# A change to a kernel

A Trainium2 kernel in raw Bass. Each change is traced through the code before it is run; then its result is given, and at the end why.

## The inputs

From the reference program:

~~~python
kernel_name = 'mk_adj_resnorm_d2_adj_r2_2b12ed'
_drawn_inputs = setup_inputs
def setup_inputs(seed: int=0):
    np.random.seed(seed)
    _w = jnp.asarray
    def _rec_inputs():
        import jax
        import jax.numpy as jnp
        _gk = jax.random.key(seed)
        x = -0.000929 + 1 * jax.random.normal(jax.random.fold_in(_gk, 1), (2048, 128), jnp.float32)
        _w = (1.0 + jnp.arange(2048, dtype=jnp.float32)) ** (-0.5)
        _w = _w / _w.mean()
        _pij = jnp.clip(0.000976562 * _w[:, None] * _w[None, :], 0.0, 1.0)
        _a = jax.random.uniform(jax.random.fold_in(_gk, 2), (2048, 2048)) < _pij
        _a = jnp.logical_or(_a, jnp.eye(2048, dtype=bool))
        _af = _a.astype(jnp.float32)
        _af = _af * jax.random.uniform(jax.random.fold_in(_gk, 3), (2048, 2048), jnp.float32, 0.05, 1)
        adj = _af
        return (x, adj)
    x, adj = _rec_inputs()
    def _L0_gnn_setup():
        import jax, jax.numpy as jnp
        import numpy as np
        N = 4096
        D = 128
        key = jax.random.key(seed)
        kx, ka, kw1, kw2 = jax.random.split(key, 4)
        x = jax.random.normal(kx, (N, D), dtype=jnp.float32)
        A = jax.random.uniform(ka, (N, N), dtype=jnp.float32)
        s = 0.05
        W1 = jax.random.normal(kw1, (D, D), dtype=jnp.float32) * s
        b1 = jnp.zeros((D,), dtype=jnp.float32)
        W2 = jax.random.normal(kw2, (D, D), dtype=jnp.float32) * s
        b2 = jnp.zeros((D,), dtype=jnp.float32)
        return {'x': x, 'A': A, 'W1': W1, 'b1': b1, 'W2': W2, 'b2': b2}
    _L0_gnn_all = _L0_gnn_setup()
    _L0_gnn_in = {k: v for k, v in _L0_gnn_all.items() if k in ('W1', 'b1', 'W2', 'b2')}
    del _L0_gnn_all
    def _L1_gnn_setup():
        import jax, jax.numpy as jnp
        import numpy as np
        N = 4096
        F_IN = 128
        FILTERS = 128
        EDGE_PROB = 0.004
        key = jax.random.key(seed)
        k_x, k_a, k_w1, k_w2, k_w3 = jax.random.split(key, 5)
        x = jax.random.normal(k_x, (N, F_IN), dtype=jnp.float32)
        A = (jax.random.uniform(k_a, (N, N)) < EDGE_PROB).astype(jnp.float32)
        scale = 1.0 / np.sqrt(F_IN)
        W1 = jax.random.normal(k_w1, (F_IN, FILTERS), dtype=jnp.float32) * scale
        W2 = jax.random.normal(k_w2, (F_IN, FILTERS), dtype=jnp.float32) * scale
        W3 = jax.random.normal(k_w3, (F_IN, FILTERS), dtype=jnp.float32) * scale
        return {'x': x, 'A': A, 'W1': W1, 'W2': W2, 'W3': W3}
    _L1_gnn_all = _L1_gnn_setup()
    _L1_gnn_in = {k: v for k, v in _L1_gnn_all.items() if k in ('W1', 'W2', 'W3')}
    del _L1_gnn_all
    return {'x': x, 'adj': adj, 'L0_gnn_W1': _L0_gnn_in['W1'], 'L0_gnn_b1': _L0_gnn_in['b1'], 'L0_gnn_W2': _L0_gnn_in['W2'], 'L0_gnn_b2': _L0_gnn_in['b2'], 'L1_gnn_W1': _L1_gnn_in['W1'], 'L1_gnn_W2': _L1_gnn_in['W2'], 'L1_gnn_W3': _L1_gnn_in['W3']}
def setup_inputs(seed=0):
    import zlib
    import numpy as np
    out = dict(_drawn_inputs(seed))
    spreads = {'L0_gnn_b1': (0.0, 0.1), 'L0_gnn_b2': (0.0, 0.1)}
    factors = {}
    for name, (base, spread) in spreads.items():
        noise = np.random.default_rng([zlib.crc32(name.encode()), seed]).standard_normal(out[name].shape)
        drawn = base * np.exp(spread * noise) if base else spread * noise
        out[name] = jnp.asarray(drawn.astype(out[name].dtype))
    for name, factor in factors.items():
        out[name] = (out[name] * factor).astype(out[name].dtype)
    return out
~~~

## The kernel

This version passes the check below.

~~~python
from contextlib import ExitStack
import concourse.bass as bass
from concourse import mybir
P = 128
N = 2048
D = 128
TILES = N // P
CHUNK = 512
CHUNKS = N // CHUNK
TPC = CHUNK // P
GROUPS = 4
STREAMED = TILES // GROUPS - 1
BLOCKS = GROUPS * STREAMED
RING = 4
HOPS = 5
NORMED = (1, 4)
HALVES = 2
EPS = 1e-5
WIDE = TILES
LIFTS = {2: 0, 3: 1}
X_GROUPS = ((0, 4), (4, 8), (8, 12), (12, 16))
X_SPLIT = (0, 0, 1, 3)
LEAD = 2
WARM = 7
IN_FLIGHT = 16
F32 = mybir.dt.float32
F32R = mybir.dt.float32r
ALU = mybir.AluOpType
ACT = mybir.ActivationFunctionType
W2, B1, B2 = 0, D, D + 1
V3 = B2 + 1
PARAMS = V3 + D
BLOCK = 32
STRIPS = P // BLOCK
BY_BLOCKS = {(2, 0): 17, (2, 1): 18, (2, 2): 16, (4, 0): 15}
POSTS_AFTER = {(4, 1): 10, (4, 2): 5, **BY_BLOCKS}
def streamed(k):
    return k % (STREAMED + 1) != STREAMED
ALL = range(TILES)
TURNS = {2: [(0, range(0, 8)), (1, range(0, 8)), (0, range(8, 12)), (1, range(8, 12)), (0, range(12, 16)),
             (1, range(12, 16)), (2, ALL), (3, ALL)]}
WIDE_AFTER = {(2, 0): 9, (2, 1): 11}
def tile_order(hop):
    return [(hop, c, k) for c, tiles in TURNS.get(hop, [(c, ALL) for c in range(CHUNKS)]) for k in tiles]
def first_of(hop, c):
    return next(k for _, chunk, k in tile_order(hop) if chunk == c)
def all_steps():
    order = [step for hop in range(HOPS) for step in tile_order(hop)]
    after = {order.index((hop, c, TILES - 1)) + WIDE_AFTER.get((hop, c), 5): (hop, c, WIDE)
             for hop in LIFTS for c in range(CHUNKS)}
    steps = []
    for at, step in enumerate(order):
        steps.append(step)
        if at in after:
            steps.append(after[at])
    return steps
STEPS = all_steps()
def end_of(hop, c):
    return STEPS.index((hop, c, TILES - 1)) + 1
def post_step(hop, c):
    return end_of(hop, c) + POSTS_AFTER.get((hop, c), 4)
BEFORE = [0]
for _, _, _k in STEPS:
    BEFORE.append(BEFORE[-1] + streamed(_k))
ITEMS = BEFORE[-1]
CLOSE = {"stats": (1, 3), "moments": (2, 4), "shift": (4, 6), "apply": (5, 6, 7, 8), "high": 9, "low": 10}
LATE = {"stats": (1, 4), "moments": (2, 5), "shift": (4, 7), "apply": (5, 6, 8, 9), "high": 10, "low": 12}
WIDELY = {"stats": (2, 6), "moments": (4, 8), "shift": (6, 10), "apply": (7, 8, 11, 12), "high": 13, "low": 15}
OVERHANG = 12
LIFT_STEP = (1, 2, 0)
def evacuations(n):
    return [(hop, c) for hop in range(HOPS) for c in range(CHUNKS)
            if (hop, c) != (HOPS - 1, CHUNKS - 1) and BEFORE[end_of(hop, c)] + RING == n]
def norm_plan(hop, c):
    return LATE if (hop, c) == (1, 3) else CLOSE if hop == HOPS - 1 else WIDELY
def norms(n, part, at=None):
    return [(hop, c) for later in range(OVERHANG + RING) for hop, c in posts(n, later) if hop in NORMED
            and later == (norm_plan(hop, c)[part] if at is None else norm_plan(hop, c)[part][at])]
def posts(n, later):
    return [(hop, c) for hop in range(HOPS) for c in range(CHUNKS)
            if (hop, c) != (HOPS - 1, CHUNKS - 1) and BEFORE[post_step(hop, c)] + RING + later == n]
def graph_layers(nc: bass.Bass, a_t, lead_in, x_rows, params, lifts, scratch, out_rows):
    with ExitStack() as ctx:
        place = [1152]
        def sb(name, shape, dt=F32):
            at = place[0]
            size = 4
            for n in shape[1:]:
                size *= n
            place[0] += (size + 31) // 32 * 32
            return nc.alloc_sbuf_tensor_at(name, shape, dt, offset=at)
        def psum(name, shape, dt=F32):
            return ctx.enter_context(nc.psum_tensor(name, shape, dt))
        def sem(name):
            return ctx.enter_context(nc.semaphore(name))
        adj = sb("adj", [P, CHUNKS, BLOCKS, CHUNK])
        lead_blocks = range(BLOCKS - 5, BLOCKS)
        lead = nc.alloc_sbuf_tensor_at("lead", [P, 1 + TILES, D], F32, offset=place[0] - len(lead_blocks) * CHUNK * 4)
        resident_high = sb("resident_high", [P, CHUNKS, GROUPS, CHUNK], F32R)
        resident_raw = nc.alloc_sbuf_tensor_at("resident_raw", [P, CHUNKS, GROUPS, CHUNK], F32, offset=place[0])
        resident_low = sb("resident_low", [P, CHUNKS, GROUPS, CHUNK], F32R)
        ring_high = sb("ring_high", [P, RING, CHUNK], F32R)
        ring_low = sb("ring_low", [P, RING, CHUNK], F32R)
        turned_blocks = nc.alloc_sbuf_tensor_at("turned_blocks", [P, 2, TILES, D], F32, offset=place[0])
        operand_high = sb("operand_high", [P, 2, TILES, D], F32R)
        turned_rows = nc.alloc_sbuf_tensor_at("turned_rows", [P, 2, TILES, D], F32, offset=place[0])
        operand_low = sb("operand_low", [P, 2, TILES, D], F32R)
        nodes = sb("nodes", [P, TILES, D])
        chunk_t = sb("chunk_t", [P, CHUNK])
        par = sb("par", [P, PARAMS])
        lift_high = sb("lift_high", [P, len(LIFTS), D], F32R)
        lift_raw = nc.alloc_sbuf_tensor_at("lift_raw", [P, len(LIFTS), D], F32, offset=place[0])
        lift_low = sb("lift_low", [P, len(LIFTS), D], F32R)
        ident = sb("ident", [P, P])
        stats = sb("stats", [P, TPC, 6])
        moments = sb("moments", [P, TPC, 2])
        variance = sb("variance", [P, TPC])
        exponent = sb("exponent", [P, TPC])
        rstd = sb("rstd", [P, TPC])
        shift = sb("shift", [P, TPC])
        filters = psum("filters", [P, CHUNKS, CHUNK])
        pair = psum("pair", [P, 2, CHUNK])
        turned = psum("turned", [P, TPC, D])
        weighted = psum("weighted", [P, TPC, D])
        adj_in = [[sem(f"adj_in{c}_{n}") for n in range(BLOCKS)] for c in range(CHUNKS)]
        resident_in = [[sem(f"resident_in{c}_{j}") for j in range(GROUPS)] for c in range(CHUNKS)]
        lead_first = sem("lead_first")
        lead_sems = [sem(f"lead_in{g}") for g in range(len(X_GROUPS))]
        first_multiplied = sem("first_multiplied")
        x_in = sem("x_in")
        layer_0_in = sem("layer_0_in")
        lifts_in = sem("lifts_in")
        layer_1_in = sem("layer_1_in")
        warm_ready = sem("warm_ready")
        ident_zero = sem("ident_zero")
        ident_ready = sem("ident_ready")
        high_ready = sem("high_ready")
        low_ready = sem("low_ready")
        high_used = sem("high_used")
        low_used = sem("low_used")
        resident_high_ready = sem("resident_high_ready")
        resident_low_ready = sem("resident_low_ready")
        lift_high_ready = sem("lift_high_ready")
        lift_low_ready = sem("lift_low_ready")
        chunk_summed = sem("chunk_summed")
        chunk_evacuated = sem("chunk_evacuated")
        post_multiplied = sem("post_multiplied")
        blocks_turned = sem("blocks_turned")
        blocks_stored = [sem(f"blocks_stored{n}") for n in range(len(BY_BLOCKS))]
        rows_in = [sem(f"rows_in{n}") for n in range(len(BY_BLOCKS))]
        operand_high_ready = sem("operand_high_ready")
        operand_low_ready = sem("operand_low_ready")
        residual_added = sem("residual_added")
        stats_ready = sem("stats_ready")
        moments_ready = sem("moments_ready")
        variance_ready = sem("variance_ready")
        exponent_ready = sem("exponent_ready")
        rstd_ready = sem("rstd_ready")
        shift_ready = sem("shift_ready")
        normalised = sem("normalised")
        last_normalised = sem("last_normalised")
        out_stored = sem("out_stored")
        block = ctx.enter_context(nc.Block())
        half_tiles = TPC // HALVES
        halves = [slice(h * half_tiles, (h + 1) * half_tiles) for h in range(HALVES)]
        whole_groups = len(NORMED) * CHUNKS - 1
        def sums_of(hop, c):
            if hop in (0, 1, 4):
                return filters[:, c, :]
            if hop == 2:
                return filters[:, 3, :] if c == 2 else pair[:, c % 3, :]
            return pair[:, (c + 1) % 2, :]
        def operands(hop, c):
            return len(X_GROUPS) + hop * CHUNKS + c + 1
        def visited(hop, c):
            return hop * CHUNKS + c + 1 - sum(chunk <= (hop, c) for chunk in BY_BLOCKS)
        def by_blocks(hop, c):
            return sum(chunk <= (hop, c) for chunk in BY_BLOCKS)
        def residuals(hop, c):
            return NORMED.index(hop) * CHUNKS + c + 1
        def last_tiles(half):
            return slice(TILES - TPC + half * half_tiles, TILES - TPC + (half + 1) * half_tiles)
        last_banks = [weighted[:, 0, :], weighted[:, 1, :], turned[:, 0, :], pair[:, 0, 0:D]]
        def half_of(hop, c, half):
            return (residuals(hop, c) - 1) * HALVES + half
        def arrival(c, k):
            j, i = k // (STREAMED + 1), k % (STREAMED + 1)
            if i == STREAMED:
                return resident_in[c][j]
            return adj_in[c][j * STREAMED + i]
        def residents(c, k):
            order = tile_order(0)
            return sum(not streamed(tile) for _, _, tile in order[:order.index((0, c, k)) + 1])
        def product_of(g):
            if g < 2:
                return pair[:, g, :].rearrange("p (t d) -> p t d", d=D)
            return (turned if g == 2 else weighted)[:]
        @block.sync
        def _(sp):
            def load(c, k):
                j, i = k // (STREAMED + 1), k % (STREAMED + 1)
                if i == STREAMED:
                    sp.dma_start(resident_raw[:, c, j, :], a_t[c, :, k, :]).then_inc(arrival(c, k), 16)
                else:
                    sp.dma_start(adj[:, c, j * STREAMED + i, :], a_t[c, :, k, :]).then_inc(arrival(c, k), 16)
            for g, (first, last) in enumerate(X_GROUPS):
                part = slice(1 + (first or LEAD), 1 + last)
                sp.dma_start(lead[:, part, :], lead_in[:, part, :]).then_inc(lead_sems[g], 16)
            tiles = [(c, k) for hop, c, k in tile_order(0)]
            for n, (c, k) in enumerate(tiles):
                if n == 20:
                    sp.dma_start(par[:, W2:V3], params[:, W2:V3]).then_inc(layer_0_in, 16)
                if n >= IN_FLIGHT:
                    sp.wait_ge(arrival(*tiles[n - IN_FLIGHT]), 16)
                if c == CHUNKS - 1 and k // (STREAMED + 1) * STREAMED + k % (STREAMED + 1) == lead_blocks[0]:
                    sp.wait_ge(first_multiplied, len(X_GROUPS))
                load(c, k)
            sp.dma_start(nodes[:], x_rows[:]).then_inc(x_in, 16)
            sp.dma_start(lift_raw[:], lifts[:]).then_inc(lifts_in, 16)
            sp.dma_start(par[:, V3:], params[:, V3:]).then_inc(layer_1_in, 16)
            def store_blocks(hop, c):
                n = by_blocks(hop, c) - 1
                sp.wait_ge(blocks_turned, n + 1)
                sp.dma_start(scratch[n], turned_blocks[:, (hop + 1) % 2, c * TPC:(c + 1) * TPC, :]
                             ).then_inc(blocks_stored[n], 16)
            def load_rows(hop, c):
                n = by_blocks(hop, c) - 1
                tiles = slice(c * TPC, (c + 1) * TPC)
                sp.wait_ge(blocks_stored[n], 16)
                for j in range(STRIPS):
                    strip = scratch[n][:, :, j * BLOCK:(j + 1) * BLOCK].rearrange("(i a) t b -> a t i b", a=BLOCK)
                    rows = turned_rows[j * BLOCK:(j + 1) * BLOCK, (hop + 1) % 2, tiles, :].rearrange(
                        "a t (i b) -> a t i b", b=BLOCK)
                    sp.dma_start(rows, strip).then_inc(rows_in[n], 16)
            store_blocks(2, 0)
            store_blocks(2, 1)
            load_rows(2, 0)
            load_rows(2, 1)
            store_blocks(2, 2)
            load_rows(2, 2)
            store_blocks(4, 0)
            load_rows(4, 0)
            for c in range(CHUNKS - 1):
                tiles = slice(c * TPC, (c + 1) * TPC)
                sp.wait_ge(normalised, (CHUNKS + c + 1) * TPC)
                sp.dma_start(out_rows[:, tiles, :], nodes[:, tiles, :]).then_inc(out_stored, 16)
            sp.wait_ge(last_normalised, half_tiles)
            sp.dma_start(out_rows[:, last_tiles(0), :], nodes[:, last_tiles(0), :]).then_inc(out_stored, 16)
            sp.wait_ge(out_stored, 16 * (CHUNKS - 1 + HALVES))
        @block.gpsimd
        def _(pool):
            nc.gpsimd.memset(ident[:], 0.0).then_inc(ident_zero, 1)
            pool.wait_ge(ident_zero, 1)
            nc.gpsimd.affine_select(out=ident[:], in_=ident[:], compare_op=ALU.not_equal, fill=1.0, base=0,
                                    pattern=[[-1, P]], channel_multiplier=1).then_inc(ident_ready, 1)
            nc.gpsimd.memset(exponent[:], -0.5).then_inc(exponent_ready, 1)
            pool.wait_ge(exponent_ready, 1)
            for m in range(whole_groups * HALVES):
                n, half = m // HALVES, m % HALVES
                part = halves[half]
                if n:
                    pool.wait_ge(normalised, (n - 1) * TPC + (half + 1) * half_tiles)
                pool.wait_ge(variance_ready, m + 1)
                nc.gpsimd.tensor_tensor(rstd[:, part], variance[:, part], exponent[:, part], ALU.pow
                                        ).then_inc(rstd_ready, 1)
            pool.wait_ge(normalised, whole_groups * TPC)
            for half, part in enumerate(halves):
                pool.wait_ge(variance_ready, whole_groups * HALVES + half + 1)
                nc.gpsimd.tensor_tensor(rstd[:, part], variance[:, part], exponent[:, part], ALU.pow
                                        ).then_inc(rstd_ready, 1)
        @block.tensor
        def _(pe):
            def first_products(g):
                first, last = X_GROUPS[g]
                for t in range(first, last):
                    if t == 0:
                        pe.wait_ge(lead_first, 16)
                    if t == (first or LEAD):
                        pe.wait_ge(lead_sems[g], 16)
                    done = nc.tensor.matmul(product_of(g)[:, t - first, :], lead[:, 1 + t, :], lead[:, 0, :],
                                            start=True, stop=True)
                done.then_inc(first_multiplied, 1)
            def bank_free(hop, c):
                if hop == 0 and c == 0:
                    pe.wait_ge(operand_low_ready, len(X_GROUPS))
                elif hop in (0, 3) and c > 0:
                    pe.wait_ge(operand_low_ready, operands(hop, c - 1))
                elif hop == 1 and c > 0:
                    pe.wait_ge(residual_added, residuals(hop, c - 1))
                elif (hop, c) == (2, 3):
                    pe.wait_ge(residual_added, CHUNKS)
                elif hop == 4 and c > 1:
                    pe.wait_ge(residual_added, residuals(hop, c - 1))
            def post(hop, c):
                pe.wait_ge(chunk_evacuated, hop * CHUNKS + c + 1)
                if (hop, c) == (1, 0):
                    pe.wait_ge(ident_ready, 1)
                elif (hop, c) == (3, 0):
                    pe.wait_ge(layer_1_in, 16)
                elif (hop, c) == (0, 0):
                    pe.wait_ge(layer_0_in, 16)
                bank_free(hop, c)
                for t in range(TPC):
                    tile = chunk_t[:, t * P:(t + 1) * P]
                    if hop in (0, 3):
                        w = V3 if hop else W2
                        last = nc.tensor.matmul(weighted[:, t, :], tile, par[:, w:w + D], start=True, stop=True)
                    else:
                        last = nc.tensor.transpose(turned[:, t, :], tile, ident[:])
                last.then_inc(post_multiplied, 1)
            def tile_products(hop, c, k, n):
                j, i = k // (STREAMED + 1), k % (STREAMED + 1)
                if k == WIDE:
                    bank = filters[:, c, :]
                    y_high, y_low = lift_high[:, LIFTS[hop], :], lift_low[:, LIFTS[hop], :]
                    first, last = hop == 2, False
                    if (hop, c) == (2, 0):
                        pe.wait_ge(lift_low_ready, 1)
                else:
                    bank = sums_of(hop, c)
                    y_high, y_low = operand_high[:, hop % 2, k, :], operand_low[:, hop % 2, k, :]
                    first, last = k == first_of(hop, c) and hop != 4, k == TILES - 1
                if i < STREAMED:
                    a_high, a_low = ring_high[:, n % RING, :], ring_low[:, n % RING, :]
                    pe.wait_ge(high_ready, n + 1)
                else:
                    a_high, a_low = resident_high[:, c, j, :], resident_low[:, c, j, :]
                    if hop == 0:
                        pe.wait_ge(resident_high_ready, residents(c, k))
                nc.tensor.matmul(bank, y_low, a_high, start=first, stop=False)
                used = nc.tensor.matmul(bank, y_high, a_high, start=False, stop=False)
                if i < STREAMED:
                    used.then_inc(high_used, 1)
                    pe.wait_ge(low_ready, n + 1)
                elif hop == 0:
                    pe.wait_ge(resident_low_ready, residents(c, k))
                used = nc.tensor.matmul(bank, y_high, a_low, start=False, stop=last)
                if i < STREAMED:
                    used.then_inc(low_used, 1)
                if k == TILES - 1:
                    used.then_inc(chunk_summed, 1)
            def warm():
                nc.tensor.matmul(filters[:, 1, 0:P], chunk_t[:, 0:P], chunk_t[:, 0:P], start=True, stop=True)
            pe.wait_ge(warm_ready, 1)
            for _ in range(WARM):
                warm()
            for g in range(len(X_GROUPS)):
                first_products(g)
            n = 0
            known = [0] * HOPS
            for at, (hop, c, k) in enumerate(STEPS):
                for h in range(HOPS):
                    for chunk in range(CHUNKS):
                        if (h, chunk) != (HOPS - 1, CHUNKS - 1) and (h, chunk) not in BY_BLOCKS and post_step(h, chunk) == at:
                            post(h, chunk)
                if hop == 0 and c == 0:
                    for g, (first, _) in enumerate(X_GROUPS):
                        if first == k:
                            pe.wait_ge(operand_low_ready, g + 1)
                elif k != WIDE and k // TPC >= known[hop]:
                    known[hop] = k // TPC + 1
                    pe.wait_ge(operand_low_ready, operands(hop - 1, k // TPC))
                tile_products(hop, c, k, n)
                n += streamed(k)
            pe.wait_ge(residual_added, residuals(HOPS - 1, CHUNKS - 2))
            def add_sums(t):
                return nc.tensor.matmul(last_banks[t], chunk_t[:, t * P:(t + 1) * P], ident[:], start=False, stop=t > 0)
            first_half = nodes[:, last_tiles(0), :]
            nc.tensor.matmul(weighted[:, 0:half_tiles, :], ident[:], first_half, start=True, stop=False)
            nc.tensor.matmul(last_banks[2], ident[:], nodes[:, TILES - 2, :], start=True, stop=False)
            pe.wait_ge(chunk_evacuated, HOPS * CHUNKS)
            add_sums(0)
            add_sums(1).then_inc(post_multiplied, 1)
            nc.tensor.matmul(last_banks[3], ident[:], nodes[:, TILES - 1, :], start=True, stop=False)
            pe.wait_ge(chunk_evacuated, HOPS * CHUNKS + 1)
            add_sums(2)
            add_sums(3).then_inc(post_multiplied, 1)
        @block.scalar
        def _(act):
            def evacuate(hop, c):
                act.wait_ge(chunk_summed, hop * CHUNKS + c + 1)
                before = (hop, c - 1) if c else (hop - 1, CHUNKS - 1)
                if before in BY_BLOCKS:
                    act.wait_ge(blocks_turned, by_blocks(*before))
                elif hop or c:
                    act.wait_ge(post_multiplied, visited(*before))
                if hop < 2:
                    if (hop, c) == (0, 0):
                        act.wait_ge(layer_0_in, 16)
                    b = B2 if hop else B1
                    nc.scalar.activation(chunk_t[:], sums_of(hop, c), ACT.Relu, bias=par[:, b:b + 1]
                                         ).then_inc(chunk_evacuated, 1)
                elif hop < 4:
                    nc.scalar.activation(chunk_t[:], sums_of(hop, c), ACT.Copy).then_inc(chunk_evacuated, 1)
                else:
                    nc.scalar.activation(chunk_t[:], sums_of(hop, c), ACT.Copy, scale=1.0 / 3.0
                                         ).then_inc(chunk_evacuated, 1)
            def operand_tiles(hop, c):
                part = slice(c * TPC, (c + 1) * TPC)
                if hop == 1:
                    act.wait_ge(normalised, (c + 1) * TPC)
                    source = nodes[:, part, :]
                elif (hop, c) in BY_BLOCKS:
                    act.wait_ge(rows_in[by_blocks(hop, c) - 1], 16 * STRIPS)
                    source = turned_rows[:, (hop + 1) % 2, part, :]
                else:
                    act.wait_ge(post_multiplied, visited(hop, c))
                    source = turned[:] if hop == 2 else weighted[:]
                nc.scalar.activation(operand_high[:, (hop + 1) % 2, part, :], source, ACT.Copy
                                     ).then_inc(operand_high_ready, 1)
            def x_tiles(g):
                first, last = X_GROUPS[g]
                act.wait_ge(first_multiplied, g + 1)
                nc.scalar.activation(operand_high[:, 0, first:last, :], product_of(g), ACT.Copy
                                     ).then_inc(operand_high_ready, 1)
            def norm_apply(hop, c, t):
                tile = nodes[:, c * TPC + t, :]
                if t % half_tiles == 0:
                    act.wait_ge(shift_ready, half_of(hop, c, t // half_tiles) + 1)
                nc.scalar.activation(tile, tile, ACT.Identity, bias=shift[:, t:t + 1], scale=rstd[:, t:t + 1]
                                     ).then_inc(normalised, 1)
            def visits(n):
                for hop, c in evacuations(n):
                    evacuate(hop, c)
                for hop, c in posts(n, 0):
                    if hop in (0, 2, 3):
                        operand_tiles(hop, c)
                for t in range(TPC):
                    for hop, c in norms(n, "apply", t):
                        norm_apply(hop, c, t)
                for hop, c in norms(n, "high"):
                    if hop == 1:
                        operand_tiles(hop, c)
            first = slice(0, 1 + LEAD)
            act.dma_start(lead[:, first, :], lead_in[:, first, :]).then_inc(lead_first, 16)
            n = 0
            for at, (hop, c, k) in enumerate(STEPS):
                j, i = k // (STREAMED + 1), k % (STREAMED + 1)
                for g, step in enumerate(X_SPLIT):
                    if at == step:
                        x_tiles(g)
                if (hop, c, k) == LIFT_STEP:
                    act.wait_ge(lifts_in, 16)
                    nc.scalar.activation(lift_high[:], lift_raw[:], ACT.Copy).then_inc(lift_high_ready, 1)
                if i < STREAMED:
                    visits(n)
                    if n >= RING:
                        act.wait_ge(high_used, n - RING + 1)
                        act.wait_ge(low_ready, n - RING + 1)
                    if k == WIDE:
                        act.wait_ge(chunk_summed, hop * CHUNKS + c + 1)
                        source = sums_of(hop, c)
                    else:
                        if hop == 0:
                            act.wait_ge(arrival(c, k), 16)
                        source = adj[:, c, j * STREAMED + i, :]
                    nc.scalar.activation(ring_high[:, n % RING, :], source, ACT.Copy).then_inc(high_ready, 1)
                    n += 1
                elif hop == 0:
                    act.wait_ge(arrival(c, k), 16)
                    nc.scalar.activation(resident_high[:, c, j, :], resident_raw[:, c, j, :], ACT.Copy
                                         ).then_inc(resident_high_ready, 1)
            for n in range(ITEMS, ITEMS + OVERHANG):
                visits(n)
            act.wait_ge(chunk_summed, HOPS * CHUNKS)
            act.wait_ge(post_multiplied, visited(HOPS - 1, CHUNKS - 2))
            for half in range(HALVES):
                part = slice(half * half_tiles * P, (half + 1) * half_tiles * P)
                nc.scalar.activation(chunk_t[:, part], filters[:, CHUNKS - 1, part], ACT.Copy, scale=1.0 / 3.0
                                     ).then_inc(chunk_evacuated, 1)
            act.wait_ge(last_normalised, TPC)
            act.dma_start(out_rows[:, last_tiles(1), :], nodes[:, last_tiles(1), :]).then_inc(out_stored, 16)
        @block.vector
        def _(dve):
            def turn_blocks(hop, c):
                blocks = turned_blocks[:, (hop + 1) % 2, c * TPC:(c + 1) * TPC, :].rearrange("p t d -> p (t d)")
                dve.wait_ge(chunk_evacuated, hop * CHUNKS + c + 1)
                nc.vector.transpose(blocks, chunk_t[:]).then_inc(blocks_turned, 1)
            def residual(hop, c):
                group = nodes[:, c * TPC:(c + 1) * TPC, :]
                if (hop, c) in BY_BLOCKS:
                    dve.wait_ge(rows_in[by_blocks(hop, c) - 1], 16 * STRIPS)
                    source = turned_rows[:, (hop + 1) % 2, c * TPC:(c + 1) * TPC, :]
                else:
                    dve.wait_ge(post_multiplied, visited(hop, c))
                    source = turned[:]
                if (hop, c) == (1, 0):
                    dve.wait_ge(x_in, 16)
                elif (hop, c) == (4, 0):
                    dve.wait_ge(normalised, CHUNKS * TPC)
                nc.vector.tensor_tensor(group, source, group, ALU.add).then_inc(residual_added, 1)
            def norm_stats(hop, c, half, rows):
                for t in range(half_tiles):
                    last = nc.vector.bn_stats(stats[:, half * half_tiles + t, :], rows[t])
                last.then_inc(stats_ready, 1)
            def norm_moments(hop, c, half):
                m = half_of(hop, c, half)
                part = halves[half]
                dve.wait_ge(stats_ready, m + 1)
                if m >= HALVES:
                    dve.wait_ge(shift_ready, m - HALVES + 1)
                for t in range(half_tiles):
                    t += half * half_tiles
                    last = nc.vector.bn_aggr(moments[:, t, :], stats[:, t, :])
                last.then_inc(moments_ready, 1)
                dve.wait_ge(moments_ready, m + 1)
                nc.vector.tensor_scalar(variance[:, part], moments[:, part, 1], EPS, None, ALU.add
                                        ).then_inc(variance_ready, 1)
            def norm_shift(hop, c, half):
                m = half_of(hop, c, half)
                part = halves[half]
                dve.wait_ge(rstd_ready, m + 1)
                if m >= HALVES:
                    dve.wait_ge(normalised, (m // HALVES - 1) * TPC + (half + 1) * half_tiles)
                nc.vector.scalar_tensor_tensor(shift[:, part], moments[:, part, 0], -1.0, rstd[:, part],
                                               ALU.mult, ALU.mult).then_inc(shift_ready, 1)
            def operand_tiles(hop, c):
                part = slice(c * TPC, (c + 1) * TPC)
                dve.wait_ge(operand_high_ready, operands(hop, c))
                high, low = operand_high[:, (hop + 1) % 2, part, :], operand_low[:, (hop + 1) % 2, part, :]
                source = {1: nodes[:, part, :], 2: turned[:]}.get(hop, weighted[:])
                if hop == 2 and (hop, c) in BY_BLOCKS:
                    source = turned_rows[:, (hop + 1) % 2, part, :]
                nc.vector.tensor_tensor(low, source, high.bitcast(F32), ALU.subtract).then_inc(operand_low_ready, 1)
            def x_tiles(g):
                first, last = X_GROUPS[g]
                dve.wait_ge(operand_high_ready, g + 1)
                nc.vector.tensor_tensor(operand_low[:, 0, first:last, :], product_of(g),
                                        operand_high[:, 0, first:last, :].bitcast(F32), ALU.subtract
                                        ).then_inc(operand_low_ready, 1)
            def visits(n):
                for hop, c in evacuations(n - 1):
                    if (hop, c) in BY_BLOCKS:
                        turn_blocks(hop, c)
                for hop, c in posts(n, 0):
                    if hop in NORMED:
                        residual(hop, c)
                for hop, c in posts(n, 1):
                    if hop in (0, 2, 3):
                        operand_tiles(hop, c)
                for half in range(HALVES):
                    for hop, c in norms(n, "stats", half):
                        first = c * TPC + half * half_tiles
                        dve.wait_ge(residual_added, residuals(hop, c))
                        norm_stats(hop, c, half, [nodes[:, first + t, :] for t in range(half_tiles)])
                    for hop, c in norms(n, "moments", half):
                        norm_moments(hop, c, half)
                    for hop, c in norms(n, "shift", half):
                        norm_shift(hop, c, half)
                for hop, c in norms(n, "low"):
                    if hop == 1:
                        operand_tiles(hop, c)
            nc.vector.memset(chunk_t[:, 0:P], 0.0).then_inc(warm_ready, 1)
            n = 0
            for at, (hop, c, k) in enumerate(STEPS):
                j, i = k // (STREAMED + 1), k % (STREAMED + 1)
                for g, step in enumerate(X_SPLIT):
                    if at == step:
                        x_tiles(g)
                if (hop, c, k) == LIFT_STEP:
                    dve.wait_ge(lift_high_ready, 1)
                    nc.vector.tensor_tensor(lift_low[:], lift_raw[:], lift_high[:].bitcast(F32), ALU.subtract
                                            ).then_inc(lift_low_ready, 1)
                if i < STREAMED:
                    visits(n)
                    if n >= RING:
                        dve.wait_ge(low_used, n - RING + 1)
                    dve.wait_ge(high_ready, n + 1)
                    source = sums_of(hop, c) if k == WIDE else adj[:, c, j * STREAMED + i, :]
                    nc.vector.tensor_tensor(ring_low[:, n % RING, :], source, ring_high[:, n % RING, :].bitcast(F32),
                                            ALU.subtract).then_inc(low_ready, 1)
                    n += 1
                elif hop == 0:
                    dve.wait_ge(resident_high_ready, residents(c, k))
                    nc.vector.tensor_tensor(resident_low[:, c, j, :], resident_raw[:, c, j, :],
                                            resident_high[:, c, j, :].bitcast(F32), ALU.subtract
                                            ).then_inc(resident_low_ready, 1)
            for n in range(ITEMS, ITEMS + OVERHANG):
                visits(n)
            hop, c = HOPS - 1, CHUNKS - 1
            for half in range(HALVES):
                dve.wait_ge(post_multiplied, visited(HOPS - 1, CHUNKS - 2) + half + 1)
                norm_stats(hop, c, half, last_banks[halves[half]])
                norm_moments(hop, c, half)
            for t in range(TPC):
                if t % half_tiles == 0:
                    dve.wait_ge(rstd_ready, whole_groups * HALVES + t // half_tiles + 1)
                nc.vector.tensor_scalar(nodes[:, TILES - TPC + t, :], last_banks[t],
                                        moments[:, t, 0:1], rstd[:, t:t + 1], ALU.subtract, ALU.mult
                                        ).then_inc(last_normalised, 1)
def kernel(x, adj, L0_gnn_W1, L0_gnn_b1, L0_gnn_W2, L0_gnn_b2, L1_gnn_W1, L1_gnn_W2, L1_gnn_W3):
    import numpy as np
    import concourse.bacc as bacc
    from concourse.bass_utils import run_bass_kernel_spmd
    x, adj = np.asarray(x), np.asarray(adj)
    arrays = {
        "a_t": adj.reshape(CHUNKS, CHUNK, TILES, P).transpose(0, 3, 2, 1),
        "lead_in": np.concatenate([np.asarray(L0_gnn_W1)[:, None, :], x.T.reshape(D, TILES, P)], axis=1),
        "x_rows": x.reshape(TILES, P, D).transpose(1, 0, 2),
        "params": np.concatenate([np.asarray(L0_gnn_W2), np.asarray(L0_gnn_b1)[:, None],
                                  np.asarray(L0_gnn_b2)[:, None], np.asarray(L1_gnn_W3)], axis=1),
        "lifts": np.stack([np.asarray(L1_gnn_W1), np.asarray(L1_gnn_W2)], axis=1),
    }
    arrays = {name: np.ascontiguousarray(a) for name, a in arrays.items()}
    nc = bacc.Bacc("TRN2", target_bir_lowering=False, num_devices=1, dynamic_dma_scratch_size=1024)
    ins = [nc.dram_tensor(name, a.shape, F32, kind="ExternalInput").ap() for name, a in arrays.items()]
    out_rows = nc.dram_tensor("out_rows", (P, TILES, D), F32, kind="ExternalOutput").ap()
    scratch = nc.dram_tensor("scratch", (len(BY_BLOCKS), P, TPC, D), F32, kind="Internal").ap()
    graph_layers(nc, *ins, scratch, out_rows)
    r = run_bass_kernel_spmd(nc, [arrays], core_ids=[0])
    return np.asarray(r.results[0]["out_rows"]).transpose(1, 0, 2).reshape(N, D)
~~~

## The check

Each version is built for the chip and then run in the instruction-level simulator with its race detector on. The run must end, and the outputs must be finite and agree with the reference within bounds. A version can fail by a data race, a semaphore race, a deadlock, NaN or inf, wrong values, a read of memory that it has not written, or a refusal by the build. The simulator fills memory that was never written with NaN and refuses most reads of bytes that still belong to an earlier tile.

## Change 1, to the kernel above

~~~diff
--- before.py
+++ after.py
@@ -32,14 +32,15 @@
 PARAMS = V3 + D
 BLOCK = 32
 STRIPS = P // BLOCK
-BY_BLOCKS = {(2, 0): 17, (2, 1): 18, (2, 2): 16, (4, 0): 15}
-POSTS_AFTER = {(4, 1): 10, (4, 2): 5, **BY_BLOCKS}
+BY_BLOCKS = {(2, 0): 17, (2, 1): 18, (2, 2): 16, (2, 3): 17, (4, 0): 14}
+POSTS_AFTER = {(4, 1): 9, **BY_BLOCKS}
 def streamed(k):
     return k % (STREAMED + 1) != STREAMED
 ALL = range(TILES)
 TURNS = {2: [(0, range(0, 8)), (1, range(0, 8)), (0, range(8, 12)), (1, range(8, 12)), (0, range(12, 16)),
-             (1, range(12, 16)), (2, ALL), (3, ALL)]}
-WIDE_AFTER = {(2, 0): 9, (2, 1): 11}
+             (1, range(12, 16)), (2, ALL), (3, ALL)],
+         3: [(0, range(0, 12)), (1, range(0, 12)), (0, range(12, 16)), (1, range(12, 16)), (2, ALL), (3, ALL)]}
+WIDE_AFTER = {(2, 0): 9, (2, 1): 11, (3, 0): 4}
 def tile_order(hop):
     return [(hop, c, k) for c, tiles in TURNS.get(hop, [(c, ALL) for c in range(CHUNKS)]) for k in tiles]
 def first_of(hop, c):
@@ -238,6 +239,8 @@
             load_rows(2, 1)
             store_blocks(2, 2)
             load_rows(2, 2)
+            store_blocks(2, 3)
+            load_rows(2, 3)
             store_blocks(4, 0)
             load_rows(4, 0)
             for c in range(CHUNKS - 1):
~~~

### Trace

1. The diff, in order.
 - `BY_BLOCKS` gains (2,3): 17 and (4,0) goes 15→14. This sizes `blocks_stored`, `rows_in` and `scratch` at 5 and shifts `visited`.
 - `POSTS_AFTER`: (4,1) 10→9, and (4,2) falls to the default 4.
 - `TURNS[3]`: chunks 0 and 1 of hop 3 interleave, using `pair[:,1]` and `pair[:,0]`.
 - `WIDE_AFTER[(3,0)]` = 4.
 - sync: `store_blocks(2, 3)`, `load_rows(2, 3)`.

2. Counts. `visited(3,0)` = 13-4 = 9: PE posts are four for hop 0, four for hop 1, none for hop 2, then (3,0). `visited(3,3)` = 12, `visited(4,1)` = 13, `visited(4,2)` = 14, and the final waits are 15 and 16. `store_blocks(4,0)` has n=4 and waits `blocks_turned` 5. The counts agree.

3. Who writes the (2,3) rows? `turn_blocks(2,3)` waits `chunk_evacuated` 12 and writes buffer 1, tiles 12–15, of `turned_blocks`. The store waits `blocks_turned` 4, `load_rows` waits `blocks_stored[3]`, and ScalarE waits `rows_in[3]` at 64 before overwriting the `operand_high` alias. VectorE then takes `turned_rows` through `if hop == 2 and (hop, c) in BY_BLOCKS` and subtracts at identical addresses. Hop 1, the last reader of buffer 1, ended earlier. Closed.

4. Does that stall? Let e = `end_of(2,3)`. The (2,3) post visit is item `BEFORE[e+17]+4`. PE first needs tiles 12–15 at step e+25 (24 tiles plus WIDE(2,3)). By then ScalarE may run four items beyond `BEFORE[e+25]`, so both operand visits are reachable. SP needs nothing from that PE wait. No cycle.

5. Is `pair[:,0]` free when (3,1) starts? It held (2,3). WIDE(2,3) follows tile 4 of (3,0) and is item `BEFORE[e]+4`, the item whose ScalarE visit first evacuates (2,3). PE waits that item's `high_ready` and `low_ready`. VectorE's later turn waits `chunk_evacuated` 12, and PE waits later `low_ready` values before step e+13. Ordered. The two interleaved groups lie in different banks, so each `start` clears only its own.

6. Is `pair[:,1]` free for (3,2)? Let E = `end_of(3,0)`, B = `BEFORE[E]`. Steps E..E+3 are (3,1,12..15), items B..B+2; E+4 is WIDE(3,0), item B+3. At E+4 `post(3,0)` waits `chunk_evacuated` 13, then WIDE waits both ready semaphores for B+3. (3,2,0) starts at E+5, after both readers. Closed.

7. Does that post deadlock? ScalarE evacuates in `visits(B+4)`, after item B+3, whose waits are `high_used` B, `low_ready` B and `chunk_summed` 13. All are met before PE's E+4. `post(3,1)` at E+8 needs the evacuation in `visits(B+7)` and `operand_low_ready` for (3,0), produced in VectorE `visits(B+8)`. PE has then used B+7 items, so VectorE's item B+7 can run. No cycle.

8. Do two readers meet in one bank? For WIDE(3,0), ScalarE reads `pair[:,1]` into `ring_high` (item B+3) and directly afterwards evacuates the same bank in `visits(B+4)`. VectorE's subtraction for B+3 starts on that same `high_ready`. The evacuation waits only `chunk_summed` and `blocks_turned`, so the two reads are unordered. Every older WIDE comes at or after its evacuation visit. The Trainium skill's PSUM page counts ScalarE and VectorE reads of one bank and quadrant as a collision on silicon. Values cannot alter by ordinary read/read semantics; whether the check flags two reads is not shown. This stays open.

9. Removed `post(2,3)` took its `turned` wait for `residual_added` 4. The next writer of `turned` is `post(4,1)`. PE's hop 2 wait on `operands(1,3)` follows VectorE's residual (1,3), whose result its statistics awaited. Covered.

10. Hop 4 visits, with B0 = `BEFORE[end_of(4,0)]`: posts at B0+15, B0+23 and B0+31, eight apart, ending at B0+39, below B0+48. `post(4,2)` at four steps needs the evacuation at B0+28; PE has used B0+27 items, so ScalarE reaches it. `residual(4,1)` at B0+23 precedes the `bank_free` wait. Shift and normalisation order is unchanged.

11. Weighing: synchronisation, counters and values hold. The riskiest new access is PE's restart of `pair[:,1]` for (3,2), closed by `post(3,0)`'s `chunk_evacuated` wait and WIDE's `low_ready` wait. The one remaining exposure is the unordered read/read on that bank in step 8, which would be reported as a bank conflict if reads count. The forecast is a pass, with that reservation.

Verdict before the run: it passes the check (chance of passing: 64 in 100).

### Result

The version failed with a data race.

~~~text
PsumBankConflict: PSUM bank conflict (core 0): DVE READ(pair) and the earlier Activation READ(pair) both use PSUM bank 5, partitions 0-31, and nothing orders them: the earlier instruction is Activation instruction #236 and engine DVE is only synchronized with Activation instructions through #235.
Prior Instruction I-2652 : ACT Activation wait:S[blocks_turned]>=4 out=[dt.float32@chunk_t_61_set:[[512, 128], [1, 512]]] in=[dt.float32@pair_set+512:[[1024, 128], [1, 512]], 0, 1, 0] func=ActivationFunctionType.Copy  update:S[chunk_evacuated]++1
Current Instruction I-3623 : DVE TensorTensor wait:S[high_ready]>=173 out=[dt.float32r@ring_low_55_set:[[2048, 128], [1, 512]]] in=[dt.float32@pair_set+512:[[1024, 128], [1, 512]], dt.float32@ring_high_54_set:[[2048, 128], [1, 512]]] op=AluOpType.subtract  update:S[low_ready]++1
~~~

## Trying a fix

Step 8 found this: `high_ready` 173 belongs to item B+3 = 172, WIDE(3,0). Activation #235 feeds VectorE's subtraction of `pair[:, 1, :]`; #236 is `evacuate(3, 0)`, left unordered. Moving that evacuation one item earlier puts it before the awaited `high_ready`, as for every older WIDE.

~~~diff
--- before.py
+++ after.py
@@ -72,5 +72,5 @@
 def evacuations(n):
     return [(hop, c) for hop in range(HOPS) for c in range(CHUNKS)
-            if (hop, c) != (HOPS - 1, CHUNKS - 1) and BEFORE[end_of(hop, c)] + RING == n]
+            if (hop, c) != (HOPS - 1, CHUNKS - 1) and BEFORE[end_of(hop, c)] + RING - ((hop, c) == (3, 0)) == n]
 def norm_plan(hop, c):
     return LATE if (hop, c) == (1, 3) else CLOSE if hop == HOPS - 1 else WIDELY
~~~

`evacuate(3, 0)` now runs before ScalarE's own item 172, so `high_ready` 173 orders it ahead of VectorE's read. It waits for `chunk_summed` 13 and `blocks_turned` 4; the first needs only items through 168, and the fourth turn is due far earlier, so no cycle appears. Counter totals and space stay as they were. WIDE(3,1) at item 177 already follows its evacuation at 176. The main remaining risk is a fault elsewhere that this message hid. Chance of passing: 88 in 100.

The patched version passed the check.

The pass confirms that ordering `evacuate(3, 0)` before item 172's ring copy removes the reported conflict; the patched version was not run on a chip. The patch cures the fault with no new wait and keeps every line of the change. It gives up the copy's place ahead of the evacuation. The exception names (3,0) alone, so another small `WIDE_AFTER` would need its own; no other printed WIDE step precedes its evacuation.

## Why change 1 failed

The deciding rule is in the Trainium skill's PSUM page: two engines must not touch one bank and quadrant together, reads included. That page measured collisions with wrong data, so overlapping reads can return wrong data on a chip. Before the change, WIDE of (3,0) had the default 5, which spans four items, as many as `RING`, so the evacuation visit came just before the WIDE copy on ScalarE. The change makes it 4, which spans three items, so the copy came first and its `high_ready` no longer covered the evacuation.

The trace in hindsight. Step 8 found the exact pair and then failed to follow it. It said "Values cannot alter by ordinary read/read semantics; whether the check flags two reads is not shown." The first half contradicts the PSUM page it cites, where ScalarE-read with VectorE-read raises the error and colliding readers mostly get wrong data. The second half is true of the check as printed, which lists a data race and does not name bank conflicts; the result shows that the check reports two unordered reads of one bank as a data race.

Steps 6 and 7 had already set down the decisive numbers: WIDE(3,0) is item B+3 and the evacuation is in `visits(B+4)`. The pair was therefore unordered on every schedule. Step 11's "synchronisation, counters and values hold" is false of the synchronisation, as step 8 shows; a known unordered pair was ranked as a reservation instead of the verdict. The access that step 11 calls the riskiest, PE's restart of `pair[:,1]`, is ordered; the riskiest was the pair of reads.

The recounted figures of steps 2, 5, 7 and 10 stand.

To carry over. When a schedule constant moves a second reader of a PSUM bank, compare its item with the other engine's read: ScalarE and VectorE reads of one bank and quadrant need an order just as a write does. Here, unless a wait is added between the two reads, WIDE must not come at an earlier item than the evacuation.
